# A change to a kernel

A Trainium2 kernel in raw Bass. Each change is traced through the code before it is run; then its result is given, and at the end why.

## The inputs

From the reference program:

~~~python
kernel_name = 'mk_flamingo_gated_d2_seqx_r4_1c288c'
~~~

The reference program's inputs, by name, type and shape:

~~~text
x: float32 [2, 512, 256]
ctx_768: float32 [2, 1024, 192]
mask_BxS2_bk0: bool [2, 1024]
g_xattn: float32 [2]
g_ffn: float32 [2]
L0_xattn_ln_x_g: float32 [192]
L0_xattn_ln_x_b: float32 [192]
L0_xattn_ln_l_g: float32 [256]
L0_xattn_ln_l_b: float32 [256]
L0_xattn_qn_g: float32 [64]
L0_xattn_kn_g: float32 [64]
L0_xattn_Wq: float32 [256, 256]
L0_xattn_Wkv: float32 [512, 192]
L0_xattn_Wlkv: float32 [512, 256]
L0_xattn_Wo: float32 [256, 256]
L0_xattn_bo: float32 [256]
L0_ffn_k0: bool [512, 1024]
L0_ffn_k1: bool [1024, 1024]
L0_ffn_k2: bool [1024, 256]
L0_ffn_s0: float32 []
L0_ffn_s1: float32 []
L0_ffn_s2: float32 []
L1_xattn_Wq: float32 [256, 1024]
L1_xattn_Wk: float32 [192, 1024]
L1_xattn_Wv: float32 [192, 1024]
L1_xattn_Wo: float32 [1024, 256]
L1_xattn_bo: float32 [256]
L1_ffn_gate_w: float32 [16, 256]
L1_ffn_gate_bias: float32 [16]
L1_ffn_w1: float32 [16, 192, 256]
L1_ffn_w2: float32 [16, 256, 192]
L1_ffn_w3: float32 [16, 192, 256]
L1_ffn_ws1: float32 [192, 256]
L1_ffn_ws2: float32 [256, 192]
L1_ffn_ws3: float32 [192, 256]
~~~

## The kernel

This version passes the check below. Parts that the changes do not touch are left out, as marked.

~~~python
from contextlib import ExitStack
import concourse.bass as bass
from concourse import mybir
from concourse.alu_op_type import AluOpType as ALU
F32 = mybir.dt.float32
F32R = mybir.dt.float32r
U8 = mybir.dt.uint8
U32 = mybir.dt.uint32
I32 = mybir.dt.int32
ACT = mybir.ActivationFunctionType
AX = mybir.AxisListType
P = 128
NB, S, D = 2, 512, 256
KT = D // P
# ... lines 15 to 26 left out
MT = FF // P
# ... lines 28 to 30 left out
SCALE = DH ** -0.5
# ... lines 32 to 44 left out
CTX_BANKS = [3, 4, 2, 5]
# ... lines 46 to 51 left out
CHUNK = 1024
# ... lines 53 to 78 left out
def program(nc, stack, x_d, ctx_d, ctxT_d, mask_d, cst_d, bo_d, gbias_d, w0_d, k0_d, k1_d, k2_d, w1_d,
# ... lines 80 to 95 left out
    sums = sb("sums", [P, 32])
    rr = sb("rr", [P, 128])
    FA = sb("FA", [P, 4096])
# ... lines 99 to 104 left out
    LNH = R[:, R_LN:R_LN + 2048].rearrange("p (k n) -> p k n", k=KT)
    LNL = R[:, R_LN + 2048:R_LN + 4096].rearrange("p (k n) -> p k n", k=KT)
# ... lines 107 to 109 left out
    pair1_keys = [FA[:, 2560:3072], FA[:, 3584:4096]]
# ... lines 111 to 113 left out
    late0 = [FA[:, 2048 + D * t:2048 + D * (t + 1)] for t in range(TT)]
    late1 = [FA[:, 2048:2304], FA[:, 2304:2560], FA[:, 3584:3840], FA[:, 3840:4096]]
    early = [wst[:, 1536:1792], wst[:, 1792:2048], xs[:, 0:256], xs[:, 256:512]]
    third = [FA[:, 3584:4096], FB[:, 1024:1536]]
    latent_aff = [[FA[:, 2560:3072], FA[:, 3072:3584]], [FA[:, 3584:4096], FA[:, 1024:1536]]]
    ctx_v = [buf[:, 0:CT * DC].rearrange("p (t n) -> p t n", t=CT) for buf in (FA, wst)]
    ctx_aff = [[FB[:, 1792 + 512 * kt:2304 + 512 * kt] for kt in range(2)],
               [FA[:, 1536 + 512 * kt:2048 + 512 * kt] for kt in range(2)]]
    PS = stack.enter_context(nc.psum_tensor("PS", [P, 8, 512], F32))
    class Attention:
        def __init__(self, layer):
            self.layer = layer
            nk = NK0 if layer == 0 else NK1
            self.nk, self.kt, self.ng, self.nb = nk, nk // P, nk // 512, nk // 512
            at = R_ATT0 if layer == 0 else R_ATT1
            def take(cols):
                nonlocal at
                at += cols
                return R[:, at - cols:at]
            self.q = take(HG * 512).rearrange("p (j n) -> p j n", j=HG)
            self.k = take(HG * nk).rearrange("p (j n) -> p j n", j=HG)
            self.q_lo = (take(HG * 512) if layer == 1 else R[:, R_AT:R_AT + HG * 512]).rearrange("p (j n) -> p j n", j=HG)
            self.v = take(self.kt * 512).rearrange("p (t h c) -> p t h c", h=HG, c=P)
            self.pt = [take(2 * self.kt * 256).rearrange("p (r t n) -> p r t n", r=2, t=self.kt) for _ in range(2)]
            if layer == 1:
                self.at = [[take(1024).rearrange("p (j n) -> p j n", j=2) for _ in range(2)]] * NB
            else:
                self.at = [[R[:, at_b + 1024 * j:at_b + 1024 * (j + 1)].rearrange("p (j n) -> p j n", j=2)
                            for j in range(2)] for at_b in (R_AT, R_XC)]
            self.probs = FA[:, 0:2 * nk].rearrange("p (r n) -> p r n", r=2)
            self.spread = FA[:, 0:1024] if layer == 0 else FB[:, 0:1024]
            self.tmp = FA[:, 3072:3584].rearrange("p (r n) -> p r n", r=2)
            self.wo = (W0 if layer == 0 else W1)["wo"]
            self.score = [PS[:, 3 * r:3 * r + self.nb, :].rearrange("p b n -> p (b n)") for r in range(2)]
        def turn(self, u, g_):
            if g_ == 0:
                return PS[:, 6, :]
            return PS[:, 2, :] if self.layer == 1 else PS[:, 3 * (u % 2) + g_, :]
    L0, L1 = Attention(0), Attention(1)
    halves = [(slice(0, DH), slice(DH, P)), (slice(DH, P), slice(0, DH))]
    def key_rows(h, n):
        return halves[h][n]
    def key_block(i):
        return (i, slice(0, 512)) if i < 2 else ((i - 2) // 3, slice((i - 2) % 3 * 512, (i - 2) % 3 * 512 + 512))
    def key_low(eng, i, h):
        (rows, other), (p, cols) = halves[h], key_block(i)
        lo = L0.q_lo[rows, 2 * p + h, cols] if i < 2 else L0.k[other, 2 * p + h, cols]
        hi = (L0.q if i < 2 else L0.k)[rows, 2 * p + h, cols]
        return eng.tensor_tensor(lo, FA[rows, 512 * i:512 * i + 512], hi.bitcast(F32), ALU.subtract)
    maskbias = FB[:, 0:NCTX]
    mask8 = FB[:, NK0:NK0 + 256].bitcast(U8)
    at32 = FB[:, 1792:2816].rearrange("p (j n) -> p j n", j=2)
    h1 = [[R[:, 18432 + 4096 * j:18432 + 4096 * (j + 1)].rearrange("p (k n) -> p k n", k=MT) for j in (2 * h, 2 * h + 1)]
          for h in range(2)]
    mid_rows = [FB[:, D * t:D * t + D] for t in range(TT)]
    fw0 = R[:, 34816:36864].rearrange("p (k n) -> p k n", k=KT)
    fw1 = R[:, 36864:38912].rearrange("p (r k n) -> p r k n", r=2, k=MT)
    fh2 = R[:, 38912:40960].rearrange("p (r j n) -> p r j n", r=2, j=2)
    fw2 = R[:, 9216:9728].rearrange("p (r n) -> p r n", r=2)
    hf = FA[:, 0:1024].rearrange("p (r n) -> p r n", r=2)
    k0b = FA[:, 2560:3584].bitcast(U8).rearrange("p (k n) -> p k n", k=4)
    k12b = FB[:, 2048:2688].bitcast(U8).rearrange("p (r n) -> p r n", r=2)
    ew = [[R[:, c + 768 * j:c + 768 * (j + 1)] for j in range(2)] for c in (4096, 6144)]
    eh = R[:, 33280:35328].rearrange("p (r j n) -> p r j n", r=2, j=2)
    gw = [R[:, 9856 + 32 * j:9888 + 32 * j].rearrange("p (k n) -> p k n", k=KT) for j in range(2)]
    silu = FA[:, 0:1024].rearrange("p (r n) -> p r n", r=2)
    hful = FA[:, 1024:2048].rearrange("p (r n) -> p r n", r=2)
    gst = wst[:, 1536:1568]
    RT = FB[:, 2048:2816]
    NT = NB * TT
    slot_iota, tile_iota, spare = FB[:, 1024:1152], FB[:, 1152:1200], FB[:, 1200:1248]
    steps8, token_no, part_no = FB[:, 1248:1256], FB[:, 1256:1264], FB[:, 1264:1265]
    before16, choice_no = FB[:, 1280:1536], FB[:, 1536:1728]
    counting = bo[:, 0:256].bitcast(I32)
    earlier, all_ones = R[:, 9920:10048], R[:, 10048:10176]
    taken = R[:, 9472:9616]
    same_tile = R[:, 7680:9216].rearrange("p (n j) -> p n j", j=48)
    same_slot = R[:, 35840:39936].rearrange("p (n r) -> p n r", r=P)
    chosen = FA[:, 2048:2560].rearrange("p (t k e) -> p t k e", t=NT, k=4)
    product = FA[:, 1024:1536].rearrange("p (n e) -> p n e", e=E)
    sig = FB[:, 1792:1920].rearrange("p (t e) -> p t e", t=NT)
    weight = RT[:, 352:384]
# ... lines 196 to 199 left out
    rows_d = nc.dram_tensor("rows", (NB * S, D), F32, kind="Internal").ap()
# ... lines 201 to 209 left out
    names = (
# ... lines 211 to 215 left out
        "q_twice k_lo cx_twice pj_done pj_hi pj_lo q_lo_twice w1q_split w1o_split xc_lo "
# ... lines 217 to 227 left out
    class Steps:
        def __init__(self, eng, name):
            self.eng, self.sem, self.base, self.n = eng, s[name], 0, 0
        def __call__(self, ins):
            self.n += 1
            ins.then_inc(self.sem, 1)
        def wait(self):
            self.eng.wait_ge(self.sem, self.base + self.n)
    mm = nc.tensor.matmul
# ... lines 237 to 242 left out
    def group(out, passes, skip=False):
        for n, (a, b) in enumerate(passes):
            last = mm(out, a, b, start=(n == 0), stop=(n == len(passes) - 1), skip_group_check=skip)
# ... lines 246 to 249 left out
    def wpair(layer, name, kt, width, a, b, rows=P):
# ... lines 251 to 260 left out
    def _(sp):
# ... lines 262 to 314 left out
        def expert_load(e):
            m, h, r = e // 2, e % 2, e % 2
            full, part, c = 2 + 3 * m + 2 * h, 3 + 3 * m, slice(DH * h, DH * h + DH)
            gate_up = raw_in[r].rearrange("p (a i) -> p a i", a=4)
            cols = we_d[:, :, 0:512].rearrange("t p (a i) -> t p a i", a=4)
            sp.dma_start(gate_up[:, :, 0:P], cols[full]).then_inc(s[f"load{r}"], 16)
            sp.dma_start(gate_up[:, :, P:EI], cols[part][:, :, c]).then_inc(s[f"load{r}"], 16)
            sp.dma_start(raw_out[r][:, 0:256], we_d[full][:, 512:768]).then_inc(s[f"load{r}"], 16)
            for rows, _ in halves:
# ... lines 324 to 327 left out
                sp.dma_start(rows_d[r:r + P, :], tokens[t]).then_inc(s[f"rows_out{b}"], 16)
        for r in range(2):
            sp.dma_start(raw_in[r], we_d[r]).then_inc(s[f"ew_in{r}"], 16)
        sp.wait_ge(s["gw_split"], 1)
        for e in range(E):
            if e < 2:
                sp.wait_ge(s["ew_split"], e + 1)
            elif e < 12:
                sp.wait_ge(s["w_pool"], e - 1)
            else:
                sp.wait_ge(s["w_dve"], e - 11)
            expert_load(e)
            if e == 4:
                sp.wait_ge(s["ln_xn"], 4 * NB + 1)
                rows_store(0, late0)
            elif e == 8:
                sp.wait_ge(s["ln_xn"], 4 * NB + 2)
                rows_store(1, late1)
        sp.wait_ge(s["weighted"], 1)
        for r in range(RINGS):
            sp.wait_ge(s[f"sent{r}"], 16 * len(range(r, TILES, RINGS)))
        parts = parts_d[0:SPARE_ROWS, :].rearrange("(t p k) n -> t p (k n)", p=P, k=4)
        for t in range(NB * TT):
            sp.dma_start(back[t], parts[t]).then_inc(s[f"back_in{t}"], 16)
        for t in range(NB * TT):
            sp.wait_ge(s["out_ready"], t + 1)
            sp.dma_start(out_d[t // TT, (t % TT) * P:(t % TT) * P + P, :], x[:, t, :]).then_inc(s["stores"], 16)
        sp.wait_ge(s["stores"], 16 * NB * TT)
    @block.gpsimd
    def _(pool):
        step = Steps(pool, "pool_step")
        g = nc.gpsimd
        def split(hi, lo, src):
            step(g.tensor_scalar(hi, src, 1.0, 0.0, ALU.mult, ALU.add))
            step.wait()
            return g.tensor_tensor(lo, src, hi.bitcast(F32), ALU.subtract)
        def pair1_low(C, count):
            for n in range(2):
                pool.wait_ge(s["pj_hi"], count + n)
                for h in range(2):
                    cols = slice(512 * n, 512 * n + 512)
                    hi_rows, lo_rows = key_rows(h, n), key_rows(h, 1 - n)
                    g.tensor_tensor(L1.k[lo_rows, 2 + h, cols], pair1_keys[n][hi_rows, :],
                                    L1.k[hi_rows, 2 + h, cols].bitcast(F32), ALU.subtract).then_inc(s["k_lo"], 1)
                    pool.wait_ge(s["k_lo"], 4 * (C - 2) + 2 * n + h + 1)
        def stack_low(c, n):
            return g.tensor_scalar(WH[DC1:P, c:c + n], WL[DC1:P, c:c + n].bitcast(F32), 1.0, 0.0, ALU.mult, ALU.add)
        def copy_queries(L, C, count, slots=range(HG)):
            name = "qk0_hi" if L.layer == 0 else "pj_hi"
            for slot in slots:
                if slot % 2 == 0:
                    pool.wait_ge(s[name], count[slot // 2])
                rows, other = halves[slot % 2]
                pool.sem_inc(s["pool_free"], 1)
                g.tensor_scalar(L.q[other, slot, :], L.q[rows, slot, :].bitcast(F32), 1.0, 0.0, ALU.mult,
                                ALU.add).then_inc(s["q_twice"], 1)
                pool.wait_ge(s["q_twice"], HG * C + slot + 1)
            pool.sem_inc(s["pool_free"], 1)
        def copy_low_queries(C, p):
            pool.wait_ge(s["pj_lo"], 14 * (C - 2) + LOW_DONE[C == 2][p])
            for h, (rows, other) in enumerate(halves):
                g.tensor_scalar(L1.q_lo[other, 2 * p + h, :], L1.q_lo[rows, 2 * p + h, :].bitcast(F32), 1.0, 0.0, ALU.mult,
                                ALU.add).then_inc(s["q_lo_twice"], 1)
                pool.wait_ge(s["q_lo_twice"], HG * (C - 2) + 2 * p + h + 1)
        def zero_spare_queries(L, count):
            for h, (rows, other) in enumerate(halves):
                spare = L.q_lo.rearrange("p (a h) n -> p h a n", h=2)[other, h]
                g.memset(spare.bitcast(F32), 0.0).then_inc(s["qlo_zeroed"], 1)
                pool.wait_ge(s["qlo_zeroed"], count + h + 1)
        g.memset(XC0[1][DC1:P, 1, :].bitcast(F32), 0.0).then_inc(s["xc_zeroed"], 1)
        pool.wait_ge(s["xc_zeroed"], 1)
        zero_spare_queries(L0, 0)
        for c in range(W0_COLS // CHUNK):
            if c == 2:
                pool.wait_ge(s["cx_xn"], 1)
            pool.wait_ge(s[f"w0_in{c % 2}"], 16 * (c // 2 + 1))
            src = wst[:, (c % 2) * CHUNK:(c % 2) * CHUNK + CHUNK]
            last = split(WH[:, c * CHUNK:(c + 1) * CHUNK], WL[:, c * CHUNK:(c + 1) * CHUNK], src)
            if c == W0["kv"] // CHUNK + 1:
                step(last)
                step.wait()
                last = stack_low(W0["kv"] + 512, 512)
            last.then_inc(s["w0_split"], 1)
# ... lines 411 to 459 left out
        for j in range(2 * MT):
# ... lines 461 to 467 left out
            if j in CONTEXT_AT:
                kt, h = CONTEXT_AT[j] // 2, CONTEXT_AT[j] % 2
                pool.wait_ge(s[f"ctxT_in{h}"], 16 if kt == 0 else 48)
                for c in range(1024 * h, 1024 * h + 1024, 512):
                    cols = slice(c, c + 512)
                    last = split(XC1[0][:, kt, cols], XC1[1][:, kt, cols], FB[:, cols])
# ... lines 474 to 494 left out
        for i in range(1, NG1):
# ... lines 496 to 506 left out
            g.tensor_tensor(WL[:, 0:n], wst[:, 0:n], WH[:, 0:n].bitcast(F32), ALU.subtract).then_inc(s["pool_step"], 1)
# ... lines 508 to 521 left out
            g.tensor_tensor(WL[:, n:W1_COLS], wst[:, n:W1_COLS], WH[:, n:W1_COLS].bitcast(F32),
                            ALU.subtract).then_inc(s["w1o_split"], 1)
# ... lines 524 to 553 left out
        def expert_split(e):
# ... lines 555 to 560 left out
            g.tensor_tensor(R[:, lo:lo + 768], raw_in[r], R[:, hi:hi + 768].bitcast(F32), ALU.subtract)
            g.tensor_tensor(R[:, lo + 768:lo + 1280], raw_out[r], R[:, hi + 768:hi + 1280].bitcast(F32),
                            ALU.subtract).then_inc(s["w_pool"], 1)
# ... lines 564 to 577 left out
            g.indirect_dma_start(got[:, r, :], None, rows_d,
                                 bass.IndirectOffsetOnAxis(ap=fetch_rows[:, j:j + 1], axis=0)).then_inc(s[f"got{r}"], 16)
        def scatter(j):
            r = j % RINGS
            pool.wait_ge(s["y_out"], j + 1)
            if j >= RINGS:
                pool.wait_ge(s[f"sent{r}"], 16 * (j // RINGS))
            g.indirect_dma_start(parts_d, bass.IndirectOffsetOnAxis(ap=put_rows[:, j:j + 1], axis=0),
                                 put[:, r, :], None).then_inc(s[f"sent{r}"], 16)
        pool.wait_ge(s["slots"], 1)
        tile_of = RT[:, 32:64]
        for t in range(4, NT):
            for n in range(4 * t, 4 * t + 4):
                last = g.tensor_scalar(same_tile[:, n, :], tile_iota, tile_of[:, n:n + 1], None, ALU.is_equal)
            last.then_inc(s["same_tiles"], 1)
        pool.wait_ge(s["e_lo"], 4)
        g.memset(hrow[:, :, EI:256], 0.0).then_inc(s["hrow_zeroed"], 1)
        pool.wait_ge(s["rows_out0"], 16 * TT)
        pool.wait_ge(s["rows_out1"], 16 * TT)
        pool.wait_ge(s["fetch_set"], 1)
        for j in range(RINGS):
            gather(j)
        pool.wait_ge(s["e_y"], 4)
        expert_split(9)
        pool.wait_ge(s["put_set"], 1)
        for j in range(RINGS, TILES + 7):
            if j < TILES:
                gather(j)
            if j >= 7:
                scatter(j - 7)
    @block.tensor
    def _(pe):
        def ln_turn(n, banks, tokens=xn):
            pe.wait_ge(s["ln_xn"], n)
            for kt in range(KT):
                for t in range(TT):
# ... lines 614 to 624 stand in the diff
            p, h, qt = u // 8, (u // 2) % 2, ((u // 4) % 2) * 2 + u % 2
            if n == 0:
                first(pe, "expd", U0 + u - 1)
            elif L.layer == 0 and u >= 2:
                if n == 1:
                    pe.wait_ge(s["p_lo"], 2 * (U0 + u - 2) + 2)
                else:
                    pe.wait_ge(s["p_hi"], L.ng * (U0 + u - 2) + 3)
            tok, keys = slice(qt * P, qt * P + P), slice(n * 512, n * 512 + 512)
            if L.layer == 1:
                if n == 1:
                    paired_scores(L, p, h, tok, L.score[u % 2]).then_inc(s["scored"], 1)
                return
            last = group(L.score[u % 2][:, keys],
                         [(L.q[:, 2 * p + h, tok], L.k[:, 2 * p + h, keys]),
                          (L.q_lo[:, 2 * p + h, tok], L.k[:, 2 * p + h, keys])])
            if n == L.nb - 1:
                last.then_inc(s["scored"], 1)
            elif n == 1:
                last.then_inc(s["scored_context"], 1)
        def attention(L, b, C, filler=None):
            U0, K0 = UNITS * C, BLOCKS * C
            def turn(u, g_):
                if g_ == 0:
                    pe.wait_ge(s["expd"], U0 + u + 1)
                if L.layer == 1 or g_ == 0:
                    first(pe, "p_lo", 2 * (U0 + u) + g_ - 1)
                out = L.turn(u, g_)
                for i in range(4):
                    c = (4 * g_ + i) * P
                    last = nc.tensor.transpose(out[:, i * P:i * P + P], L.probs[:, u % 2, c:c + P], eye_ap)
                last.then_inc(s["turned"], 1)
            def values(k, half):
                hd = 2 * (k // 4) + k % 2
                if half == 0:
                    pe.wait_ge(s["p_lo"], 2 * U0 + 4 * k + 4)
# ... lines 661 to 664 left out
                for kt in range(half * n, half * n + n):
                    for j in range(2):
                        last = mm(PS[:, 7, 0:256], L.v[:, kt, hd, :], L.pt[j][:, k % 2, kt, :],
# ... lines 668 to 683 left out
            for u in range(UNITS + 2):
                if L.layer == 1 and u + 2 == UNITS // 2:
                    pe.wait_ge(s["k_lo"], 4 * (C - 1))
# ... lines 687 to 715 left out
        def out_rows(L, C):
            pe.wait_ge(s["rspread"], 2 * C + 2)
            for p in range(2):
                for qt in range(TT):
                    c = 512 * p + P * qt
                    last = mm(PS[:, 2 + 3 * p, qt * P:qt * P + P], L.spread[:, c:c + P], eye_ap, start=True, stop=True)
                last.then_inc(s["rbc"], 1)
        def out_project(L, b, C, parts=range(2), banks=(6, 7)):
# ... lines 724 to 744 left out
        for b in range(NB):
# ... lines 746 to 750 left out
            def square_sums(i):
                pe.wait_ge(s["qk0_sq"], 8 * b + i + 1)
                for tt in range(TT):
                    last = mm(PS[:, 4, i * 8 + tt * 2:i * 8 + tt * 2 + 2],
# ... lines 755 to 758 left out
            for i in range(8):
                if i >= 4:
                    pe.wait_ge(s["qk0_sq"], 8 * b + i - 3)
                if i < 2:
                    passes = three([(wpair(0, "q", kt, 256, i * P, i * P + P), lat[kt]) for kt in range(KT)])
                else:
                    p, n = (i - 2) // 3, (i - 2) % 3
                    if n < 2:
                        passes = context_passes(0, "kv", 512, p * P, p * P + P, XC0, n * 512, n * 512 + 512, True)
                    else:
                        passes = three([(wpair(0, "lkv", kt, 512, p * P, p * P + P), lat[kt]) for kt in range(KT)])
                group(PS[:, i % 4, :], passes).then_inc(s["qk0_done"], 1)
# ... lines 771 to 773 left out
            def value_tile(t):
                if t >= 3:
                    pe.wait_ge(s["v0_lo"], 12 * b + t - 2)
                if t < CT:
                    passes = context_passes(0, "kv", 512, 256, 512, XC0, t * P, t * P + P, False)
                else:
                    c = (t - CT) * P
                    passes = three([((LNH0[:, kt, c:c + P], LNL0[:, kt, c:c + P]), wpair(0, "lkv", kt, 512, 256, 512))
                                    for kt in range(KT)])
                group(PS[:, 5 + t % 3, 0:256], passes).then_inc(s["v0_done"], 1)
            for t in range(3):
                value_tile(t)
            for i in range(8):
# ... lines 787 to 789 left out
                for tt in range(TT):
                    for h, (rows, other) in enumerate(halves):
                        c = 8 * i + 2 * tt + h
                        last = mm(PS[rows, i % 4, tt * P:tt * P + P], rr[:, c:c + 1].to_broadcast([P, DH]), eye_ap,
# ... lines 794 to 812 left out
        for j in range(2 * MT):
# ... lines 814 to 817 left out
            if j == 0:
                pe.wait_ge(s["zeroed"], 1)
                for n in range(5):
                    for w in range(2):
                        mm(PS[:, 4 + w, :], zero, LNH[:, 0, 512:1024], start=True, stop=False, skip_group_check=True)
# ... lines 823 to 826 left out
            passes = [(fw0[:, kt, m * P:m * P + P], X[:, kt, h * 512:h * 512 + 512])
                      for kt in range(KT) for X in (LNH, LNL)]
            group(PS[:, j % 4, :], passes).then_inc(s["f1_done"], 1)
        def project(b, J0, jobs, order=NEXT_ORDER, banks=NEXT_BANKS, freed=NEXT_FREED):
            for n in jobs:
# ... lines 832 to 835 left out
                if j < 2:
                    passes = three([(wpair(1, "q", kt, 256, j * P, j * P + P),
                                     (LNH[:, kt, b * S:b * S + S], LNL[:, kt, b * S:b * S + S])) for kt in range(KT)])
                elif j < 6:
                    p, c = (j - 2) // 2, NCTX * b + (j - 2) % 2 * 512
                    passes = context_passes(1, "k", 256, p * P, p * P + P, XC1, c, c + 512, True)
                else:
                    c = NCTX * b + (j - 6) * P
                    passes = context_passes(1, "v", 256, 0, 256, XC1, c, c + P, False)
                    out = out[:, 0:256]
                group(out, passes).then_inc(s["pj_done"], 1)
        pe.wait_ge(s["zeroed"], 1)
        for w in range(4):
            last = mm(PS[:, 4 + w, :], zero, LNH[:, 0, 0:512], start=True, stop=False, skip_group_check=True)
        def ffn2(j):
# ... lines 851 to 855 left out
            passes = [(fw1[:, r, kt, :], X[:, kt, :]) for kt in range(MT) for X in h1[h]]
            group(PS[:, r, :], passes).then_inc(s["f2_done"], 1)
        def ffn3(j):
# ... lines 859 to 861 left out
            for tt in range(TT):
                T = TT * h + tt
                for part in range(2):
                    last = mm(PS[:, 4 + T // 2, (T % 2) * D:(T % 2) * D + D], fh2[:, r, part, tt * P:tt * P + P],
# ... lines 866 to 888 left out
        def router(b):
            pe.wait_ge(s["ln_lo"], 6 * NB + 2 * (b + 1))
            for t in range(TT * b, TT * b + TT):
                c = t * P
                passes = three([((LNH[:, kt, c:c + P], LNL[:, kt, c:c + P]), (gw[0][:, kt, :], gw[1][:, kt, :]))
                                for kt in range(KT)])
                last = group(PS[:, 3, t * E:t * E + E], passes)
# ... lines 896 to 961 left out
        def zero_banks(w):
            return mm(PS[:, w, :], zero, LNH[:, 0, 0:512], start=True, stop=False, skip_group_check=True)
# ... lines 964 to 972 left out
        def down(j, tile, h):
            pe.wait_ge(s["e_lo"], j + 1)
            for tt in range(TT):
                T = TT * h + tt
                for a, w in three([((eh[:, h, 0, tt * P:tt * P + P], eh[:, h, 1, tt * P:tt * P + P]),
                                    (ew[tile][0][:, 512:768], ew[tile][1][:, 512:768]))]):
                    last = mm(PS[:, 4 + T // 2, (T % 2) * D:(T % 2) * D + D], a, w,
# ... lines 980 to 1006 left out
        mm(PS[:, 0, 0:144], earlier, taken, start=True, stop=False, skip_group_check=True)
        for t in range(NT):
            last = mm(PS[:, 0, E * (t + 1):144].rearrange("p (t e) -> p t e", e=E), all_ones,
# ... lines 1010 to 1013 left out
        for t in range(NT):
            first(pe, "same_tiles", t - 3)
            pe.wait_ge(s["same_slots"], t + 1)
            for k in range(4):
                last = mm(PS[:, 1, 48 * k:48 * k + 48], same_slot[:, 4 * t + k, :], same_tile[:, 4 * t + k, :],
# ... lines 1019 to 1021 left out
        at = {}
# ... lines 1023 to 1030 left out
        def tile_gate_up(j):
# ... lines 1032 to 1047 left out
            passes = []
            for kt in range(KT):
# ... lines 1050 to 1052 left out
                passes += [(x_hi, w_hi), (x_lo, w_hi), (x_hi, w_lo)]
            group(out, passes).then_inc(s["gu_done"], 1)
# ... lines 1055 to 1084 left out
    def _(act):
        a_ = nc.scalar.activation
        col = {n: cst[:, i:i + 1] for i, n in enumerate(CONST)}
        def ln_root(n, cols=TT):
            act.wait_ge(s["ln_var"], n)
            a_(rstd[:, 8:8 + cols], rstd[:, 0:cols], ACT.Sqrt).then_inc(s["ln_std"], 1)
        def ln_split(n, b, dst, banks=None):
            act.wait_ge(s["ln_turned"], n)
            for kt in range(KT):
                a_(dst[:, kt, b * S:b * S + S], PS[:, (banks or LN_BANKS[b])[kt], :], ACT.Copy).then_inc(s["ln_hi"], 1)
        def exp(L, C, u):
# ... lines 1096 to 1102 left out
            a_(L.probs[:, u % 2, :], L.score[u % 2], ACT.Exp, bias=nmax[:, u % 2:u % 2 + 1], scale=1.0,
               accum_out=sums[:, u:u + 1]).then_inc(s["expd"], 1)
        def load_exp():
            a_(rstd[:, 12:13], half_ones[:, 0:1], ACT.Exp)
        def attention(L, b, C, filler=None):
            U0, K0 = UNITS * C, BLOCKS * C
            G0 = L.ng * UNITS * C if L.layer == 0 else 32 * C + 32
            def out_copy(k):
# ... lines 1111 to 1113 left out
                a_(L.tmp[DH * h:DH * h + DH, k % 2, :], PS[0:DH, 7, 0:256], ACT.Copy).then_inc(s["o_tmp"], 1)
            if L.layer == 0:
                exp(L, C, 0)
            for u in range(UNITS + 3):
# ... lines 1118 to 1121 left out
                if u < UNITS:
                    for g_ in range(L.ng):
# ... lines 1124 to 1127 left out
                        if g_ == 2:
# ... lines 1129 to 1132 left out
                            a_(third[u % 2], L.turn(u, g_), ACT.Copy).then_inc(s["p_hi"], 1)
                            continue
                        a_(L.pt[0][:, (u // 2) % 2, 4 * g_:4 * g_ + 4, (u % 2) * P:(u % 2) * P + P],
                           L.turn(u, g_).rearrange("p (t n) -> p t n", t=4), ACT.Copy).then_inc(s["p_hi"], 1)
# ... lines 1137 to 1140 left out
        def out_hi(L, b, C):
            for p in range(2):
                act.wait_ge(s["at_norm"], 2 * C + p + 1)
                a_(L.at[b][0][:, p, :], at32[:, p, :], ACT.Copy).then_inc(s["at_hi"], 1)
        act.wait_ge(s["cst_in"], 80)
        a_(tg[:, 0:4], cst[:, CONST.index("gx0"):CONST.index("gx0") + 4], ACT.Tanh).then_inc(s["gates"], 1)
        def context_root(b):
            act.wait_ge(s["cx_var"], b + 1)
            a_(rr[:, CT:2 * CT], rr[:, 0:CT], ACT.Sqrt).then_inc(s["cx_std"], 1)
        def latents(b):
            act.wait_ge(s["ln_turned"], b + 1)
            for kt in range(KT):
                gain = dict(bias=col[f"ln_l_b{kt}"], scale=col[f"ln_l_g{kt}"])
                a_(latent_aff[b][kt], PS[:, kt, :], ACT.Identity, **gain).then_inc(s["ln_aff"], 1)
                a_(LNH0[:, kt, :], PS[:, kt, :], ACT.Identity, **gain).then_inc(s["ln_hi"], 1)
        def context(b, i):
# ... lines 1157 to 1160 left out
            src = PS[0:rows, CTX_BANKS[i], :]
            gain = dict(bias=col[f"ln_x_b{kt}"][0:rows], scale=col[f"ln_x_g{kt}"][0:rows])
            a_(ctx_aff[b][kt][0:rows, :], src, ACT.Identity, **gain).then_inc(s["cx_aff"], 1)
            a_(XC0[0][0:rows, kt, gg * 512:gg * 512 + 512], src, ACT.Identity, **gain).then_inc(s["cx_hi"], 1)
# ... lines 1165 to 1170 left out
        for b in range(NB):
            for i in range(8):
                act.wait_ge(s["qk0_done"], 8 * b + i + 1)
                a_(FA[:, 512 * i:512 * i + 512], PS[:, i % 4, :], ACT.Copy).then_inc(s["qk0_raw"], 1)
                first(act, "qk0_ss", 8 * b + i - 1)
                a_(FB[:, 1792 + 512 * (i % 2):2304 + 512 * (i % 2)], PS[:, i % 4, :], ACT.Square).then_inc(s["qk0_sq"], 1)
# ... lines 1177 to 1184 left out
            a_(rr[:, 64:128], PS[:, 4, 0:64], ACT.Sqrt).then_inc(s["qk0_norm"], 1)
            def value_hi(t):
                act.wait_ge(s["v0_done"], 12 * b + t + 1)
                a_(L0.v[:, t, :, 0:DH], PS[:, 5 + t % 3, 0:256].rearrange("p (h c) -> p h c", h=HG),
                   ACT.Copy).then_inc(s["v0_hi"], 1)
            for t in range(3):
                value_hi(t)
            for i in range(8):
                value_hi(3 + i)
                act.wait_ge(s["qk0_scaled"], 8 * b + i + 1)
                p, cols = key_block(i)
                for h, (rows, other) in enumerate(halves):
                    last = a_((L0.q if i < 2 else L0.k)[rows, 2 * p + h, cols], FA[rows, 512 * i:512 * i + 512], ACT.Copy)
                last.then_inc(s["qk0_hi"], 1)
            value_hi(11)
            load_exp()
            act.wait_ge(s["qk0_lo"], 8 * b + 3)
            act.wait_ge(s["qk0_lo_pool"], 8 * b + 3)
            def next_norm(u):
                if u == UNITS + 1:
                    if b == 0:
                        act.wait_ge(s["p_third"], UNITS)
                        latents(1)
                    else:
                        ln_split(NB + 1, 0, LNH)
            attention(L0, b, b, next_norm)
            out_hi(L0, b, b)
            if b == 0:
                for i in range(4):
                    context(1, i)
        for j in range(2 * MT):
            if j == 2:
                ln_root(2 * NB + 2)
            elif j == 6:
                ln_split(NB + 2, 1, LNH)
            act.wait_ge(s["f1_done"], j + 1)
            if j >= 2:
                act.wait_ge(s["f_lo"], j - 1)
            h, m = j // MT, j % MT
            a_(h1[h][0][:, m, :], PS[:, j % 4, :], ACT.Relu, scale=tg[:, 4:5]).then_inc(s["f_hi"], 1)
            a_(hf[:, j % 2, :], PS[:, j % 4, :], ACT.Relu, scale=tg[:, 4:5]).then_inc(s["f_act"], 1)
        def project_hi(C, J0, jobs, order=NEXT_ORDER, banks=NEXT_BANKS):
            for n in jobs:
                j = order[n]
                act.wait_ge(s["pj_done"], J0 + n + 1)
                src = PS[:, banks[n], :]
                if j < 6:
                    for h, (rows, other) in enumerate(halves):
                        if j < 2:
                            ins = a_(L1.q[rows, 2 * j + h, :], src[rows, :], ACT.Copy, scale=SCALE)
                        else:
                            p, i = (j - 2) // 2, (j - 2) % 2
                            ins = a_(L1.k[key_rows(h, i), 2 * p + h, 512 * i:512 * i + 512], src[rows, :], ACT.Copy)
                else:
                    ins = a_(L1.v[:, j - 6, :, 0:DH], src[:, 0:256].rearrange("p (h c) -> p h c", h=HG), ACT.Copy)
                if j in (4, 5):
                    first(act, "k_lo", 4 * (C - 2))
                    if j == 4:
                        ins = a_(pair1_keys[0], src, ACT.Copy)
                    else:
                        for rows, other in halves:
                            ins = a_(pair1_keys[1][other, :], src[rows, :], ACT.Copy)
                ins.then_inc(s["pj_hi"], 1)
        def first_hi(jobs):
            project_hi(NB, 0, jobs, FIRST_ORDER, FIRST_BANKS)
        for j in range(2 * MT):
            act.wait_ge(s["f2_done"], j + 1)
            act.wait_ge(s["f3_done"], AHEAD_F3 + j - 1)
            a_(fh2[:, j % 2, 0, :], PS[:, j % 2, :], ACT.Relu, scale=tg[:, 5:6]).then_inc(s["f_hi"], 1)
            act.wait_ge(s["f_lo"], 2 * MT + j - 1)
            a_(hf[:, j % 2, :], PS[:, j % 2, :], ACT.Relu, scale=tg[:, 5:6]).then_inc(s["f_act"], 1)
            if 9 <= j < 13:
                first_hi(range(j - 9, j - 8))
            if j == 10:
                ln_root(3 * NB + 1)
            elif j == 13:
                ln_split(2 * NB + 1, 0, LNH, HIDDEN_TURN)
        def block(C, b, late=True, more=True):
            J1 = 14 * (C - 1)
            def fill(u):
                if not late:
                    if u == 3:
                        ln_root(3 * NB + 2)
                    elif u in (6, 8):
                        kt = u // 2 - 3
                        act.wait_ge(s["ln_turned" if kt else "ln_half"], 2 * NB + 2 if kt else 1)
                        a_(LNH[:, kt, S:2 * S], PS[:, 5, :], ACT.Copy).then_inc(s["ln_hi"], 1)
                if more:
                    project_hi(C + 1, J1, {UNITS - 2: range(1), UNITS: range(1, 2), UNITS + 1: range(2, 4)}.get(u, ()))
                elif u == 8:
                    ln_root(4 * NB + 1)
            attention(L1, b, C, fill)
            if not more:
                ln_split(3 * NB + 1, 0, LNH)
                out_hi(L1, b, C)
                return
            project_hi(C + 1, J1, range(4, 6))
            exp(L1, C + 1, 0)
            project_hi(C + 1, J1, range(6, 9))
            out_hi(L1, b, C)
            project_hi(C + 1, J1, range(9, 14))
# ... lines 1286 to 1293 left out
        def job(j, h):
            act.wait_ge(s["g_done"], j + 1)
            a_(silu[:, h, :], PS[:, 2 * h, :], ACT.Silu).then_inc(s["e_silu"], 1)
            act.wait_ge(s["e_full"], j + 1)
            first(act, "e_y", j - 1)
            a_(eh[:, h, 0, :], hful[:, h, :], ACT.Copy).then_inc(s["e_hi"], 1)
# ... lines 1300 to 1303 left out
        a_(FB[:, 1792:1920], PS[:, 3, 0:P], ACT.Sigmoid).then_inc(s["gate_sig"], 1)
        for c in range(1, 4):
            job(c, c % 2)
        def expert_hi(e):
# ... lines 1308 to 1315 left out
            a_(R[:, hi:hi + 768], raw_in[r], ACT.Copy)
            a_(R[:, hi + 768:hi + 1280], raw_out[r], ACT.Copy).then_inc(s["w_hi"], 1)
        def rows_hi(j):
            act.wait_ge(s["xt_done"], j + 1)
            first(act, "gu_done", j - 1)
            a_(xt[:, j % 2, 0, :], PS[:, j % 2, 0:256], ACT.Copy).then_inc(s["xt_hi"], 1)
        def tile_silu(j):
            act.wait_ge(s["gu_done"], j + 1)
            first(act, "h_done", j - 1)
            a_(silu_t[:, j % 2, :], PS[:, 2 + j % 2, 0:EI], ACT.Silu).then_inc(s["silu_done"], 1)
        def hidden_hi(j):
            act.wait_ge(s["ht_done"], j + 1)
            first(act, "y_done", j - 1)
            a_(ht[:, j % 2, 0:256], PS[:, 4 + j % 2, 0:256], ACT.Copy).then_inc(s["ht_hi"], 1)
        def rows_out(j):
# ... lines 1331 to 1333 left out
            a_(put[:, j % RINGS, :], PS[:, 6 + j % 2, 0:256], ACT.Copy).then_inc(s["y_out"], 1)
# ... lines 1335 to 1349 left out
    def _(dve):
        step = Steps(dve, "dve_step")
        v = nc.vector
        def inc(ins, name):
            ins.then_inc(s[name], 1)
        def statistics(src, tiles, means, var, inv):
            for t in range(tiles):
                last = v.bn_stats(st6[:, t, :], src(t))
# ... lines 1358 to 1366 left out
        def norm_statistics(src):
            inc(statistics(src, TT, mv, rstd[:, 4:8], rstd[:, 0:TT]), "ln_var")
        def norm_apply(n, src, dst=xn):
            dve.wait_ge(s["ln_std"], n)
            for t in range(TT):
                last = v.tensor_scalar(dst[t], src(t), mv[:, t, 0:1], rstd[:, 8 + t:9 + t], ALU.subtract, ALU.mult)
            inc(last, "ln_xn")
        def norm(n, src, dst=xn):
            norm_statistics(src)
            norm_apply(n, src, dst)
# ... lines 1377 to 1379 left out
        def context_apply(b):
            dve.wait_ge(s["cx_std"], b + 1)
            for t in range(CT):
                last = v.tensor_scalar(ctx_v[b][:, t, :], ctx_v[b][:, t, :], mvc[:, t, 0:1], rr[:, CT + t:CT + t + 1],
                                       ALU.subtract, ALU.mult)
# ... lines 1385 to 1387 left out
        def split_norm(n, b, banks=None):
            for kt in range(KT):
                dve.wait_ge(s["ln_hi"], 2 * (n - 1) + kt + 1)
                cols = slice(b * S, b * S + S)
                inc(v.tensor_tensor(LNL[:, kt, cols], PS[:, (banks or LN_BANKS[b])[kt], :], LNH[:, kt, cols].bitcast(F32), ALU.subtract), "ln_lo")
# ... lines 1393 to 1409 left out
        def attention(L, b, C, filler=None):
            U0, K0 = UNITS * C, BLOCKS * C
            G0 = L.ng * UNITS * C if L.layer == 0 else 32 * C + 32
            def split(u):
                for g_ in range(2):
# ... lines 1415 to 1417 left out
                    inc(v.tensor_tensor(lo, turned, hi.bitcast(F32), ALU.subtract), "p_lo")
            def out_sum(k):
# ... lines 1420 to 1423 left out
                rows = slice(DH * h, DH * h + DH)
                inc(v.tensor_tensor(at32[rows, p, qh * 256:qh * 256 + 256], PS[DH:P, 7, 0:256], L.tmp[rows, k % 2, :],
                                    ALU.add), "o_sum")
            def spread_sums():
# ... lines 1428 to 1432 left out
                for p in range(2):
                    for qh in range(2):
                        src = rr[:, 8 * p + 4 * qh:8 * p + 4 * qh + 4].rearrange("p (h q) -> p q h", h=2)
                        dst = L.spread[:, 512 * p + 256 * qh:512 * p + 256 * qh + 256].rearrange("p (q h c) -> p q h c", q=2, h=2)
                        last = v.tensor_copy(dst, src.unsqueeze(3).to_broadcast([P, 2, 2, DH]))
# ... lines 1438 to 1460 left out
        def out_lo(L, b, C):
            for p in range(2):
                dve.wait_ge(s["at_hi"], 2 * C + p + 1)
                inc(v.tensor_tensor(L.at[b][1][:, p, :], at32[:, p, :], L.at[b][0][:, p, :].bitcast(F32), ALU.subtract), "at_lo")
        def out_add(L, b, C, parts=range(2), banks=(6, 7)):
# ... lines 1466 to 1478 left out
        def latents_lo(b):
            for kt in range(KT):
                dve.wait_ge(s["ln_hi"], 2 * b + kt + 1)
                inc(v.tensor_tensor(LNL0[:, kt, :], latent_aff[b][kt],
                                    LNH0[:, kt, :].bitcast(F32), ALU.subtract), "ln_lo")
        def context_lo(b, i):
            gg, kt = i // 2, i % 2
            rows = P if kt == 0 else DC1
            cols = slice(gg * 512, gg * 512 + 512)
            dve.wait_ge(s["cx_hi"], 4 * b + i + 1)
            inc(v.tensor_tensor(XC0[1][0:rows, kt, cols], ctx_aff[b][kt][0:rows, :],
                                XC0[0][0:rows, kt, cols].bitcast(F32), ALU.subtract), "cx_lo")
# ... lines 1491 to 1506 left out
        for b in range(NB):
# ... lines 1508 to 1526 left out
            def value_lo(t):
                dve.wait_ge(s["v0_hi"], 12 * b + t + 1)
                inc(v.tensor_tensor(L0.v[:, t, :, DH:P], PS[:, 5 + t % 3, 0:256].rearrange("p (h c) -> p h c", h=HG),
                                    L0.v[:, t, :, 0:DH].bitcast(F32), ALU.subtract), "v0_lo")
# ... lines 1531 to 1557 left out
                    context_lo(1, i)
                mask_bias(1)
            else:
                dve.wait_ge(s["k0_in"], 16)
                for kt in range(KT):
                    inc(v.tensor_tensor(fw0[:, kt, :], k0b[:, kt, :], k0b[:, KT + kt, :], ALU.subtract), "fw0_ready")
            out_add(L0, b, b)
        dve.wait_ge(s["x_att"], 4)
        norm(2 * NB + 2, x_tiles(1))
        def ffn_low(j, r, hi, lo):
            dve.wait_ge(s["f_act"], j + 1)
            inc(v.tensor_tensor(lo, hf[:, r, :], hi.bitcast(F32), ALU.subtract), "f_lo")
        for j in range(2 * MT):
            h, m = j // MT, j % MT
            if j == 6:
                split_norm(NB + 2, 1)
            dve.wait_ge(s["f_hi"], j + 1)
            ffn_low(j, j % 2, h1[h][0][:, m, :], h1[h][1][:, m, :])
        def x_update(gate, name, banks=range(4)):
            for w in banks:
                xt = x[:, 2 * w:2 * w + 2, :].rearrange("p t n -> p (t n)")
                last = v.scalar_tensor_tensor(xt, PS[:, 4 + w, :], tg[:, gate:gate + 1], xt, ALU.mult, ALU.add)
            return last
        def project_lo(J0, jobs, order=NEXT_ORDER, banks=NEXT_BANKS):
            for n in jobs:
                j = order[n]
                dve.wait_ge(s["pj_hi"], J0 + n + 1)
                if j in (4, 5):
                    dve.wait_ge(s["pj_lo"], J0 + n)
                    dve.sem_inc(s["pj_lo"], 1)
                    continue
                src = PS[:, banks[n], :]
                if j < 6:
                    for h, (rows, other) in enumerate(halves):
                        if j < 2:
                            ins = v.scalar_tensor_tensor(L1.q_lo[rows, 2 * j + h, :], src[rows, :], SCALE,
                                                         L1.q[rows, 2 * j + h, :].bitcast(F32), ALU.mult, ALU.subtract)
                        else:
                            p, i = (j - 2) // 2, (j - 2) % 2
                            cols = slice(512 * i, 512 * i + 512)
                            ins = v.tensor_tensor(L1.k[key_rows(h, 1 - i), 2 * p + h, cols], src[rows, :],
                                                  L1.k[key_rows(h, i), 2 * p + h, cols].bitcast(F32), ALU.subtract)
                else:
                    ins = v.tensor_tensor(L1.v[:, j - 6, :, DH:P], src[:, 0:256].rearrange("p (h c) -> p h c", h=HG),
                                          L1.v[:, j - 6, :, 0:DH].bitcast(F32), ALU.subtract)
                inc(ins, "pj_lo")
        def ffn_out(b):
            dve.wait_ge(s["f3_done"], AHEAD_F3 + MT * (b + 1))
            inc(x_update(6, "x_ffn", range(2 * b, 2 * b + 2)), "x_ffn")
        def first_lo(jobs):
            project_lo(0, jobs, FIRST_ORDER, FIRST_BANKS)
        dve.wait_ge(s["bo_in"], 32)
        inc(v.tensor_scalar(bo[:, :], bo[:, :], tg[:, 1:2], None, ALU.mult), "bo_gated")
        for j in range(2 * MT):
            dve.wait_ge(s["f3_done"], AHEAD_F3 + j - 1)
            dve.wait_ge(s["f_hi"], 2 * MT + j + 1)
            ffn_low(2 * MT + j, j % 2, fh2[:, j % 2, 0, :], fh2[:, j % 2, 1, :])
            if j == 8:
                ffn_out(0)
            elif j == 9:
                dve.wait_ge(s["x_ffn"], 1)
                norm_statistics(x_tiles(0))
            elif j == 10:
                dve.wait_ge(s["ln_turned"], 2 * NB)
                norm_apply(3 * NB + 1, x_tiles(0))
                first_lo(range(1))
            elif j == 11:
                first_lo(range(1, 2))
            elif j == 12:
                first_lo(range(2, 4))
            elif j == 13:
                split_norm(2 * NB + 1, 0, HIDDEN_TURN)
        def block(C, b, late=True, more=True):
            J1 = 14 * (C - 1)
            def fill(u):
                if not late:
                    if u == 2:
                        dve.wait_ge(s["x_ffn"], 2)
                        norm_statistics(x_tiles(1))
                    elif u == 4:
                        dve.wait_ge(s["xc_lo"], 4)
                        norm_apply(3 * NB + 2, x_tiles(1), mid_rows)
                    elif u in (6, 8):
                        kt = u // 2 - 3
                        dve.wait_ge(s["ln_hi"], 4 * NB + 3 + kt)
                        inc(v.tensor_tensor(LNL[:, kt, S:2 * S], PS[:, 5, :], LNH[:, kt, S:2 * S].bitcast(F32), ALU.subtract),
# ... lines 1644 to 1653 left out
                elif u == 10:
                    dve.wait_ge(s["k_lo"], 4 * (C - 1))
# ... lines 1656 to 1683 left out
        def job_low(j, h):
            dve.wait_ge(s["e_hi"], j + 1)
            inc(v.tensor_tensor(eh[:, h, 1, :], hful[:, h, :], eh[:, h, 0, :].bitcast(F32), ALU.subtract), "e_lo")
# ... lines 1687 to 1698 left out
        def do(ins):
            step(ins)
# ... lines 1701 to 1707 left out
        top, mid, low, grp = (RT[:, 256 + 32 * k:288 + 32 * k] for k in range(4))
        do(v.tensor_tensor(top, hi2[:, :, 0], hi2[:, :, 1], ALU.max))
        do(v.tensor_tensor(mid, hi2[:, :, 0], hi2[:, :, 1], ALU.min))
        do(v.tensor_tensor(low, lo2[:, :, 0], lo2[:, :, 1], ALU.max))
        do(v.tensor_tensor(mid, mid, low, ALU.max))
# ... lines 1713 to 1773 left out
        do(v.tensor_scalar(tile_of, tile_of, WHOLE_TILES, None, ALU.subtract))
        inc(v.tensor_tensor(row_of, slot, tile_of, ALU.subtract), "slots")
# ... lines 1776 to 1811 left out
        def expert_lo(e):
            dve.wait_ge(s["w_hi"], e - 9)
            r, hi, lo = e % 2, expert_at(e), expert_at(e) + WX // 2
            v.tensor_tensor(R[:, lo:lo + 768], raw_in[r], R[:, hi:hi + 768].bitcast(F32), ALU.subtract)
            inc(v.tensor_tensor(R[:, lo + 768:lo + 1280], raw_out[r], R[:, hi + 768:hi + 1280].bitcast(F32), ALU.subtract),
                "w_dve")
        def rows_lo(j):
            dve.wait_ge(s["xt_hi"], j + 1)
            inc(v.tensor_tensor(xt[:, j % 2, 1, :], PS[:, j % 2, 0:256], xt[:, j % 2, 0, :].bitcast(F32), ALU.subtract), "xt_lo")
# ... lines 1821 to 1824 left out
        def hidden_lo(j):
            dve.wait_ge(s["ht_hi"], j + 1)
            buf = ht[:, j % 2, :]
            v.tensor_tensor(buf[:, 256:384], PS[:, 4 + j % 2, 0:128], buf[:, 0:128].bitcast(F32), ALU.subtract)
            inc(v.tensor_tensor(buf[DH:P, 128:256], PS[0:DH, 4 + j % 2, 128:256], buf[0:DH, 128:256].bitcast(F32), ALU.subtract),
# ... lines 1830 to 1865 left out
def kernel(**inputs):
# ... lines 1867 to 1870 left out
    def pack(*parts):
        out = []
        for w in parts:
            rows, cols = w.shape
            tiles = -(-rows // 128)
            full = np.zeros((tiles * 128, cols), w.dtype)
# ... lines 1877 to 1879 left out
            out.append(full.reshape(tiles, 128, cols).transpose(1, 0, 2).reshape(128, tiles * cols))
# ... lines 1881 to 1924 left out
~~~

## The check

Each version is built for the chip and then run in the instruction-level simulator with its race detector on. The run must end, and the outputs must be finite and agree with the reference within bounds. A version can fail by a data race, a semaphore race, a deadlock, NaN or inf, wrong values, a read of memory that it has not written, or a refusal by the build. The simulator fills memory that was never written with NaN and refuses most reads of bytes that still belong to an earlier tile. The race detector takes semaphore waits and drains, with what follows from them, as order. Queue order serves between TensorE's matmuls and transposes, except in the row-tile case below; on another engine it does not order a compute instruction's write after an earlier compute instruction's read, whatever the distance. It also counts as data races, when nothing orders them, two engines on one PSUM bank and 32-partition quadrant, reads included; two matmuls from different row tiles of one tiling mode into one bank and quadrant; and two Pool instructions in which different Q7 cores both read or both write the same 16 partitions, the cores being counted from each operand's start partition. A wait on an engine's compute instruction covers its earlier compute instructions. Most reads of SBUF or PSUM bytes last written under another tensor's name are refused, padding included.

## Change 1, to the kernel above

~~~diff
--- before.py
+++ after.py
@@ -614,11 +614,12 @@
                     last = nc.tensor.transpose(PS[:, banks[kt], t * P:t * P + P], tokens[t][:, kt * P:kt * P + P], eye_ap)
             last.then_inc(s["ln_turned"], 1)
         def paired_scores(L, p, h, tok, out):
-            blocks = [(key_rows(h, n), slice(512 * n, 512 * n + 512)) for n in range(2)]
-            for rows, keys in blocks:
-                mm(out[:, keys], L.q[:, 2 * p + h, tok], L.k[:, 2 * p + h, keys], start=True, stop=False)
-            for rows, keys in blocks:
-                last = mm(out[:, keys], L.q_lo[rows, 2 * p + h, tok], L.k[rows, 2 * p + h, keys], start=False, stop=True)
+            passes = [(L.q, 0), (L.q_lo, 0), (L.q, 1)]
+            for i, (q, low) in enumerate(passes):
+                for n in range(2):
+                    rows, keys = key_rows(h, n ^ low), slice(512 * n, 512 * n + 512)
+                    last = mm(out[:, keys], q[rows, 2 * p + h, tok], L.k[rows, 2 * p + h, keys], start=(i == 0),
+                              stop=(i == 2))
             return last
         def scores(L, C, u, n):
             U0 = UNITS * C
~~~

### Trace

1. The diff has one hunk, the body of `paired_scores`.
   - The first pair, 128-row products `L.q[:, ...]` by `L.k[:, ...]`, goes. Its two 64-row replacements are passes `(L.q, 0)` and `(L.q, 1)`.
   - The `q_lo` products stay as pass 1, now with `stop=False`.
   - Each call now issues six matmuls instead of four. `start` is on i = 0 and `stop` on i = 2.
   - Buffers: `L1.q`, `L1.q_lo` and `L1.k` in SBUF. PSUM is `L.score[u % 2]`, `PS[:, 3 * r:3 * r + self.nb, :]`. Semaphore `scored` still rides on the returned `last`. No new name or shape appears.

2. Arithmetic: do the six matmuls give the same sum? `project_hi` writes `L1.k[key_rows(h, i), ...]` with the high part, and `project_lo` or `pair1_low` writes the low part at `key_rows(h, 1 - i)`. For h = 0, n = 0 the high part is in rows 0-63 and the low part in rows 64-127.
   - Pass 0 takes rows `key_rows(0, 0)` = 0-63: q·k_hi.
   - Pass 1 takes the same rows: q_lo·k_hi.
   - Pass 2 takes `key_rows(0, 1)` = 64-127: q·k_lo.
   The former 128-row product was q·k_hi + q·k_lo, with q present in both halves through `copy_queries`. The sum agrees, and for n = 1 `n ^ low` gives 1, 1, 0, which mirrors it. For h = 1 the two halves swap.

3. Are all the rows written before they are read? Both halves of `q` and both halves of `k` were read by the old first pair. `q_lo[rows]` for n = 0 and 1 was read at the same rows by the old second pair. No new bytes are read, so the existing waits before the call guard the same set.

4. Accumulation flags: each n has its own bank. With u even, `score[0]` is banks 0 and 1 (`nb` = `NK1 // 512`; `keys` covers 1024 columns). With u odd, the banks are 3 and 4. Pass 0 with `start=True` writes 512 fp32, a full bank, over 128 partitions. It clears that bank's bits and overwrites, and passes 1 and 2 accumulate. Bank 1's start does not touch bank 0. Operand legality: 64 rows starting at 0 or 64 are the same kind of operand as the old `q_lo` products.

5. Row tiles: which part of the array does each matmul use? For h = 0, u even, in issue order:
   - i0 n0: rows 0-63, bank 0
   - i0 n1: rows 64-127, bank 1
   - i1 n0: rows 0-63, bank 0
   - i1 n1: rows 64-127, bank 1
   - i2 n0: rows 64-127, bank 0
   - i2 n1: rows 0-63, bank 1
   Through pass 1 each bank stays with one row tile. In pass 2 the assignment crosses: bank 0 is written from row tile 64 after writes from row tile 0, and bank 1 the other way round.

6. Does anything order i1 n0 (tile 0, bank 0) before i2 n0 (tile 64, bank 0)? Between them stands only i1 n1, on row tile 64, whose queue order with i2 n0 says nothing about tile 0. The body has no `wait_ge` between passes. The Trainium skill's PSUM page says different row tiles cannot access one PSUM bank at the same time and that software must synchronise them. It measured `PSUM_COLLISION` (or silently wrong sums at 1-2 columns) for two such writes of one tiling mode into one bank and quadrant. In-order start and finish on TensorE does not keep two 512-column matmuls from overlapping, since its tiling section shows tiles of different row groups starting about 4 ns apart. The check likewise withholds queue order across row tiles of one tiling mode that write one bank and quadrant.

7. Did the old code meet this? Its first pair used all 128 rows, a different mode with a single row tile. Its second pair kept bank 0 on one 64-row tile and bank 1 on the other: n0 on `key_rows(h, 0)`, n1 on `key_rows(h, 1)`. No bank received two different 64-row tiles within a call. The crossing comes from `n ^ low` with low = 1 in the new code, and it is present for both values of h.

8. Remaining places: `.then_inc(s["scored"], 1)` sits on i2 n1, the last in program order, and a wait on it covers the earlier instructions, so the exp read is ordered. The count stays one per unit, so no wait changes its value and no deadlock arises. The next unit writes the other pair of banks.

9. Weighing: the sum, flags, reads and semaphore counts hold. The pass 1 to pass 2 crossing puts two 64-row tiles into one bank and all its quadrants, with no wait between, on every layer 1 unit. The forecast is a data race reported between these matmuls at the first layer 1 score, a PSUM bank conflict. No build refusal or deadlock shows ahead of it.

Verdict before the run: it fails with a data race (chance of passing: 4 in 100).

### Result

The version failed with a data race.

~~~text
PsumBankConflict: PSUM bank conflict (core 0): PE WRITE(PS) and the earlier PE WRITE(PS) both use PSUM bank 0, partitions 0-31, and nothing orders them: the earlier instruction is PE instruction #2011 and engine PE is only synchronized with PE instructions through #1984. PSUM collision: two Tensor Engine matmuls from different row tiles (stationary operands at SBUF partitions 0 and 64, tiling mode 64x128) write the same PSUM bank quadrant (partitions 0-127 and 0-127) without ordering. The PE array runs different row tiles of one tiling mode concurrently; on trn2 this is NRT error 1004 (PSUM_COLLISION) at 4 or more fp32 columns per matmul and silently wrong sums at 1-2 columns.
Prior Instruction I-4153 :  PE Matmult out=[dt.float32@PS_set:[[4096, 128], [1, 512]]] in=[dt.float32r@R_set+20480:[[40960, 64], [1, 512]], dt.float32r@R_set+24576:[[40960, 64], [1, 128]]] start_tensor_calc=False stop_tensor_calc=False tile_size=(64, 128) tile_position=(0, 0) 
Current Instruction I-4155 :  PE Matmult out=[dt.float32@PS_set:[[4096, 128], [1, 512]]] in=[dt.float32r@R_set+2641920:[[40960, 64], [1, 512]], dt.float32r@R_set+2639872:[[40960, 64], [1, 128]]] start_tensor_calc=False stop_tensor_calc=True tile_size=(64, 128) tile_position=(64, 0) 
~~~

## Trying a fix

Step 6 found it: the `PsumBankConflict` pairs I-4153 (pass 1, n = 0, row tile 0) with I-4155 (pass 2, n = 0, row tile 64) in bank 0. `n ^ low` sets the crossing off. The repair tried here supplies a completion wait before pass 2; it covers both banks.

~~~diff
--- before.py
+++ after.py
@@ -614,7 +614,12 @@
                     last = nc.tensor.transpose(PS[:, banks[kt], t * P:t * P + P], tokens[t][:, kt * P:kt * P + P], eye_ap)
             last.then_inc(s["ln_turned"], 1)
+        pair_half = Steps(pe, "scored_context")
+        pair_half.base = NB * UNITS
         def paired_scores(L, p, h, tok, out):
             passes = [(L.q, 0), (L.q_lo, 0), (L.q, 1)]
             for i, (q, low) in enumerate(passes):
+                if i == 2:
+                    pair_half(last)
+                    pair_half.wait()
                 for n in range(2):
                     rows, keys = key_rows(h, n ^ low), slice(512 * n, 512 * n + 512)
~~~

The last matmul of pass 1 raises `scored_context`, and TensorE waits for it before pass 2, which orders both tiles in both banks. Layer 0 is done with that semaphore: likely one increment per unit, `NB * UNITS` in all, hence the base. Later increments follow those its waits counted. The risks are a left-out use of the semaphore and a second row-tile meeting elsewhere; a base too high would deadlock. Both look unlikely. Chance of passing: 87 in 100.

The patched version passed the check.

The pass confirms that the wait before pass 2 orders the two 64-row tiles in both banks, and that the outputs stay within bounds; the patched version was not run on a chip. The patch cures the fault. It gives up the overlap of pass 2 with pass 1 and lends `scored_context` a second use. The base `NB * UNITS` was a guess at left-out lines, said to be likely; the run bears it out. The printed code shows no other place to mend.

## Why change 1 failed

The rule comes from the check's text and the message: queue order does not serve across row tiles of one tiling mode that write one bank and quadrant. The PSUM page agrees that different row tiles may not access one bank at the same time. Before the change, the second pair kept each bank on one 64-row tile, so no such crossing arose.

A chip may be harmed: the PSUM page measured error 1004 at four or more columns, and these matmuls write 512 (this version was not run on a chip).

The trace in hindsight. The decisive work is step 5's issue table with step 6's question whether anything orders i1 n0 before i2 n0; both steps hold, and the run reported that very pair. Step 7 rightly says that the earlier kernel kept each bank on one 64-row tile after its 128-row pair. The failing run left the arithmetic of step 2 untested, since the race came first. The patched version keeps the same six products, and its pass bears that arithmetic out within the check's bounds.

To carry over. When matmuls run on different row tiles, as when a 128-row one is split into 64-row ones, list the row tile, PSUM bank and quadrants of each in issue order: where two row tiles of one mode write the same bank and quadrant, a completion wait or an explicit drain must order them, or the layout must keep that bank and quadrant on one tile.
